# A change to a kernel

A Trainium2 kernel in raw Bass. Each change is traced through the code before it is run; then its result is given, and at the end why.

## The inputs

From the reference program:

~~~python
kernel_name = 'mk_adj_ffn_d1_adj_r2_bff4db'
_drawn_inputs = setup_inputs
def setup_inputs(seed: int=0):
    np.random.seed(seed)
    _w = jnp.asarray
    def _rec_inputs():
        import jax
        import jax.numpy as jnp
        _gk = jax.random.key(seed)
        x = -0.0002928 + 1 * jax.random.normal(jax.random.fold_in(_gk, 1), (64, 128, 128), jnp.float32)
        _w = (1.0 + jnp.arange(128, dtype=jnp.float32)) ** (-0.5)
        _w = _w / _w.mean()
        _pij = jnp.clip(0.03125 * _w[:, None] * _w[None, :], 0.0, 1.0)
        _a = jax.random.uniform(jax.random.fold_in(_gk, 2), (64, 128, 128)) < _pij
        adj = _a.astype(jnp.int32)
        return (x, adj)
    x, adj = _rec_inputs()
    def _L0_gnn_setup():
        import jax, jax.numpy as jnp
        import numpy as np
        ALPHA = 0.2
        NEG_BIG = -9000000000000000.0
        key = jax.random.key(seed)
        k1, k2, k3, k4 = jax.random.split(key, 4)
        B, N, Fin, Fout = (8, 1024, 128, 128)
        h = jax.random.normal(k1, (B, N, Fin), dtype=jnp.float32)
        adj = jax.random.randint(k2, (B, N, N), 0, 2, dtype=jnp.int32)
        gain = 1.414
        limW = gain * np.sqrt(6.0 / (Fin + Fout))
        W = jax.random.uniform(k3, (Fin, Fout), dtype=jnp.float32, minval=-limW, maxval=limW)
        lima = gain * np.sqrt(6.0 / (2 * Fout + 1))
        a = jax.random.uniform(k4, (2 * Fout, 1), dtype=jnp.float32, minval=-lima, maxval=lima)
        return {'h': h, 'adj': adj, 'W': W, 'a': a}
    _L0_gnn_all = _L0_gnn_setup()
    _L0_gnn_in = {k: v for k, v in _L0_gnn_all.items() if k in ('W', 'a')}
    del _L0_gnn_all
    def _L0_ffn_setup():
        import jax, jax.numpy as jnp
        import numpy as np
        D_MODEL = 128
        N_EXPERTS = 16
        HIDDEN = 256
        SCALE = 0.02
        key = jax.random.key(seed)
        ks = jax.random.split(key, 5)
        x = jax.random.normal(ks[0], (4, 4096, D_MODEL), dtype=jnp.float32)
        gate_w = jax.random.normal(ks[1], (D_MODEL, N_EXPERTS), dtype=jnp.float32) * SCALE
        gate_b = jnp.zeros((N_EXPERTS,), dtype=jnp.float32)
        w1 = jax.random.normal(ks[2], (N_EXPERTS, D_MODEL, HIDDEN), dtype=jnp.float32) * SCALE
        w2 = jax.random.normal(ks[3], (N_EXPERTS, D_MODEL, HIDDEN), dtype=jnp.float32) * SCALE
        w3 = jax.random.normal(ks[4], (N_EXPERTS, HIDDEN, D_MODEL), dtype=jnp.float32) * SCALE
        return {'x': x, 'gate_w': gate_w, 'gate_b': gate_b, 'w1': w1, 'w2': w2, 'w3': w3}
    _L0_ffn_all = _L0_ffn_setup()
    _L0_ffn_in = {k: v for k, v in _L0_ffn_all.items() if k in ('gate_w', 'gate_b', 'w1', 'w2', 'w3')}
    del _L0_ffn_all
    return {'x': x, 'adj': adj, 'L0_gnn_W': _L0_gnn_in['W'], 'L0_gnn_a': _L0_gnn_in['a'], 'L0_ffn_gate_w': _L0_ffn_in['gate_w'], 'L0_ffn_gate_b': _L0_ffn_in['gate_b'], 'L0_ffn_w1': _L0_ffn_in['w1'], 'L0_ffn_w2': _L0_ffn_in['w2'], 'L0_ffn_w3': _L0_ffn_in['w3']}
def setup_inputs(seed=0):
    import zlib
    import numpy as np
    out = dict(_drawn_inputs(seed))
    spreads = {'L0_ffn_gate_b': (0.0, 0.8)}
    factors = {'L0_ffn_gate_w': 8.0, 'L0_ffn_w1': 8.0, 'L0_ffn_w2': 8.0, 'L0_ffn_w3': 8.0}
    for name, (base, spread) in spreads.items():
        noise = np.random.default_rng([zlib.crc32(name.encode()), seed]).standard_normal(out[name].shape)
        drawn = base * np.exp(spread * noise) if base else spread * noise
        out[name] = jnp.asarray(drawn.astype(out[name].dtype))
    for name, factor in factors.items():
        out[name] = (out[name] * factor).astype(out[name].dtype)
    return out
~~~

## The kernel

This version passes the check below. Parts that the changes do not touch are left out, as marked.

~~~python
from contextlib import ExitStack
import concourse.bass as bass
from concourse import mybir
F32 = mybir.dt.float32
F32R = mybir.dt.float32r
F16 = mybir.dt.float16
BF16 = mybir.dt.bfloat16
I32 = mybir.dt.int32
U32 = mybir.dt.uint32
ALU = mybir.AluOpType
ACT = mybir.ActivationFunctionType
AX_X = mybir.AxisListType.X
P = 128
EPS = 1e-5
ALPHA = 0.2
NEG_BIG = -9000000000000000.0
def gnn_moe_kernel(nc, x, adj, gnn_w, gnn_a, gate_w, gate_b, w1, w2, w3, out):
    B, N, D = x.shape
    E, _, H = w1.shape
    assert N == P and D == P and H == 2 * P and E == 16
    Q = 4
    GROUPS = B // Q
    A = 4
    H_EARLY = 3
    PAYS = 4
    TOKENS = B * N
    K = 2
    REGION = TOKENS + P
    assert REGION % P == 0
    NOWHERE = K * TOKENS
    ROW = D + 4
    U = 28
    U_OWN = 16
    TILES = K * TOKENS // P + E - 1
    COUNT_BASE = REGION // P
    CHUNKS = 8
    C = B // CHUNKS
    PER_CHUNK = GROUPS // CHUNKS
    EARLY = 2
    SEGS = 2 + CHUNKS - 1 - EARLY
    EARLY_TILES = ((EARLY + 1) * C * P * K - E * (P - 1)) // P + 1
    HIDT_BY_ACT = 86
    RES = 3
    GATES_AT = 80
    RES_AT = (90, 90, 90, 106, 122, 138, TILES, TILES)
    ADD_AT = (86, 94, 102, 110, 118, 130, TILES + 3, TILES + 3)
    def last_tile_of(chunk):
        return -(-(chunk + 1) * C * P * K // P) + E - 2
    STORE_AT = tuple(a + C + 14 for a in ADD_AT)
    assert STORE_AT[CHUNKS - 4] < TILES <= STORE_AT[CHUNKS - 3] and RES_AT[CHUNKS - 3] < TILES == RES_AT[CHUNKS - 2]
    for c in range(CHUNKS):
        assert RES_AT[c] - U < ADD_AT[c]
        if c >= RES:
            assert ADD_AT[c - RES] + C <= ADD_AT[c]
    W3_BEHIND = 3
    R = 4
    rows_dram = nc.dram_tensor("dispatched_rows", [E * REGION + P, ROW], F32).ap()
    result_dram = nc.dram_tensor("expert_results", [K * TOKENS, D], F32).ap()
    ctx = ExitStack()
    with ctx:
        def sb(name, shape, dt):
            return ctx.enter_context(nc.sbuf_tensor(name, shape, dt))
        def sem(name):
            return ctx.enter_context(nc.semaphore(name))
        bank = [ctx.enter_context(nc.psum_tensor(f"bank{i}", [P, 512], F32)) for i in range(8)]
        hT_ps, z_ps, wh_ps, pT_ps, o_ps, h2T_ps, logit_ps, rank_ps = bank
        xT_ps, mlp_ps, gT_ps, y_ps = bank[0:2], bank[2:4], bank[4:6], bank[6:8]
        x_all = sb("x_all", [P, B * D], F32)
        W = 4 * H
        w12_split = sb("w12_split", [P, E * W], F32R)
# ... lines 71 to 73 left out
        before = sb("before", [P, P], F16)
        after = sb("after", [P, P], F16)
# ... lines 76 to 99 left out
        spare = sb("spare", [P, (U - U_OWN) * (ROW + D)], F32)
        h = spare[:, 0:Q * D]
        hT = spare[:, Q * D:Q * (D + N)]
        mask = spare[:, Q * (D + N):Q * (D + 2 * N)].bitcast(BF16).rearrange("p (s n) -> p s n", s=2)
        wh_at = (U - U_OWN) * ROW
        assert wh_at >= Q * (D + 2 * N) and wh_at + 2 * Q * D <= (U - U_OWN) * (ROW + D)
        wh = spare[:, wh_at:wh_at + 2 * Q * D].rearrange("p (s n) -> p s n", s=2)
        rows_spare = spare[:, 0:(U - U_OWN) * ROW].rearrange("p (u r) -> p u r", r=ROW)
        y_spare = spare[:, wh_at:(U - U_OWN) * (ROW + D)].rearrange("p (u r) -> p u r", r=D)
        work = sb("work", [P, 12 * Q * N], F32)
        assert 12 * Q * N == RES * K * C * D
        relu_z = work[:, 0 * Q * N:1 * Q * N]
        neg_e = work[:, 1 * Q * N:2 * Q * N]
        neg_max = sb("neg_max", [P, 2, Q], F32)
        prob = work[:, 2 * Q * N:3 * Q * N]
        row_sum = sb("row_sum", [P, 2, Q], F32)
        inv_sum = sb("inv_sum", [P, Q], F32)
        probT = work[:, 3 * Q * N:4 * Q * N]
        v1m = work[:, 4 * Q * N:5 * Q * N]
        exp_v = work[:, 5 * Q * N:6 * Q * N]
        pre = work[:, 6 * Q * N:7 * Q * N]
        pay = sb("pay", [P, PAYS, K, Q, ROW], F32)
        h2T = work[:, 7 * Q * N:8 * Q * N]
        adj_s = work[:, 8 * Q * N:12 * Q * N].bitcast(I32).rearrange("p (a n) -> p a n", a=A)
        top = sb("top", [P, Q, 8], F32)
        top_i = sb("top_i", [P, Q, 8], U32)
# ... lines 126 to 130 left out
        pos = sb("pos", [P, PAYS, K, Q], I32)
        gate = sb("gate", [P, K, B], F32)
        tanh_gap = sb("tanh_gap", [P, B], F32)
        end_i = sb("end_i", [P, E], I32)
        upto = sb("upto", [P, SEGS, E], F32)
        cnt_i = sb("cnt_i", [P, SEGS, E], I32)
        ntile_i = sb("ntile_i", [P, SEGS, E], I32)
        ntile = sb("ntile", [P, SEGS, E], F32)
        fresh = sb("fresh", [P, SEGS, E], F32)
        ones_e = sb("ones_e", [P, SEGS * E], F32)
        last_tile = sb("last_tile", [P, SEGS * E], F32)
        ahead = sb("ahead", [P, SEGS * E], F32)
        start_at = sb("start_at", [P, SEGS * E + 1], F32)
        jump = sb("jump", [P, SEGS * E], F32)
        passed = sb("passed", [P, 2, SEGS * E], F32)
        passed_jump = sb("passed_jump", [P, 2, SEGS * E], F32)
        n_passed = sb("n_passed", [P, 2], F32)
        jumped = sb("jumped", [P, 2], F32)
        n_passed_i = sb("n_passed_i", [P, 2], I32)
        row_f = sb("row_f", [P, 2], F32)
        table_e = sb("table_e", [P, 2], I32)
        table_r = sb("table_r", [P, 2], I32)
        full_i = sb("full_i", [P, E], I32)
        full = sb("full", [P, E], F32)
        full_end = sb("full_end", [P, E], F32)
        over = sb("over", [P, E], F32)
        over_full = sb("over_full", [P, E], F32)
        n_over = sb("n_over", [P, 1], F32)
# ... lines 159 to 168 left out
        y = sb("y", [P, U_OWN, D], F32)
        res = work[:, :].rearrange("p (s k n) -> p s k n", s=RES, k=K)
        x_in = [sem(f"x_in{i}") for i in range(A)]
        gnn_in = sem("gnn_in")
# ... lines 173 to 179 left out
        y_out = [sem(f"y_out{i}") for i in range(U)]
        res_in = [[sem(f"res_in{i}_{k}") for k in range(K)] for i in range(RES)]
        out_done = sem("out_done")
        pool_const = sem("pool_const")
        dve_const = sem("dve_const")
# ... lines 185 to 226 left out
        rank_of_done = sem("rank_of_done")
        rest_done = sem("rest_done")
        end_done = sem("end_done")
        tab_step = sem("tab_step")
# ... lines 231 to 240 left out
        hid_done = sem("hid_done")
        hidT_done = sem("hidT_done")
        hidT_copied = sem("hidT_copied")
        y_done = sem("y_done")
        y_copied = sem("y_copied")
        first_added = sem("first_added")
        sum_done = sem("sum_done")
        def wait(eng, s, value):
            if not isinstance(value, int) or value > 0:
                eng.wait_ge(s, value)
        def valid(n, end):
            return 0 <= n < end
        def iterations(body):
            for it in range(-2, GROUPS + 2):
                body(it, it % 2)
        def tiles(body, first):
            for n in range(first, TILES + W3_BEHIND):
                body(n)
        def rows_at(n, first, last):
            j = n % U
            return rows[:, j, first:last] if j < U_OWN else rows_spare[:, j - U_OWN, first:last]
        def y_at(n):
            j = n % U
            return y[:, j, :] if j < U_OWN else y_spare[:, j - U_OWN, :]
        def table_at(early, table, n):
            if n < EARLY_TILES:
                return early[n:n + 1, 0:1]
            return table[n % P:n % P + 1, n // P:n // P + 1]
        def slot_sent(g):
            return 16 * Q * (g // PAYS)
        def cols(t, g, n=Q * D):
            return t[:, bass.ds(g * n, n)]
        def fill_up(eng, first, end):
            ends = [eng.alloc_register(f"end{e}") for e in range(first, end)]
            eng.wait_ge(end_done, 1)
            eng.reg_load(ends, end_i[0:1, first:end])
            for reg in ends:
                row = eng.snap(reg, donate=True, min_val=0, max_val=E * REGION - P)
                eng.dma_start(rows_dram[bass.ds(row, P), :], zero_rows[:, :]).then_inc(filled, 16)
        block = ctx.enter_context(nc.Block())
        @block.sync
        def _(sp):
            x_v = x.rearrange("b n f -> n b f")
            adj_v = adj.rearrange("b n m -> n b m")
            def load_x(g):
                sp.dma_start(x_all[:, g * Q * D:(g + 1) * Q * D].rearrange("p (q f) -> p q f", q=Q),
                             x_v[:, g * Q:(g + 1) * Q, :]).then_inc(x_in[g % A], 16)
            def load_adj(g):
                wait(sp, mask_done, g - A + 1)
                sp.dma_start(adj_s[:, g % A, :].rearrange("p (q m) -> p q m", q=Q),
                             adj_v[:, g * Q:(g + 1) * Q, :]).then_inc(adj_in[g % A], 16)
            def load_weights(e):
                for k, w in enumerate((w1, w2)):
                    sp.dma_start(w12_split[:, e * W + (2 + k) * H:e * W + (3 + k) * H].bitcast(F32),
                                 w[e, :, :]).then_inc(w12_in[e % (E // 2)], 16)
                sp.dma_start(w3s[:, e * (2 * D):(e + 1) * (2 * D)].rearrange("p (c d) -> p c d", c=2),
                             w3[e, :, :].rearrange("(c p) d -> p c d", c=2)).then_inc(w3_in, 16)
            load_x(0)
            sp.dma_start(gw[:, :], gnn_w).then_inc(gnn_in, 16)
            sp.dma_start(a_col[:, :], gnn_a.rearrange("(k f) o -> f (k o)", k=2),
                         allow_slow_non_contiguous=True).then_inc(gnn_in, 16)
            load_adj(0)
# ... lines 303 to 307 left out
            load_adj(3)
            sp.dma_start(gate_ws[:, :], gate_w).then_inc(gate_in, 16)
            for q in range(Q):
                sp.dma_start(bias_row[:, q, :], gate_b.rearrange("(a e) -> a e", a=1)).then_inc(gate_in, 16)
            assert E == GROUPS
            for g in range(A, GROUPS):
                load_adj(g)
                load_x(g)
                load_weights(g - A)
            for e in range(E - A, E):
                load_weights(e)
            sp.wait_ge(pool_const, 1)
            sp.wait_ge(dve_const, 1)
            sp.dma_start(rows_dram[E * REGION:E * REGION + P, :], zero_rows[:, :]).then_inc(filled, 16)
            def load_rows(n):
                trip, j = divmod(n, U)
                if n == EARLY_TILES:
                    sp.wait_ge(table_done, 1)
                first = sp.value_load(table_at(early_r, table_r, n), min_val=0, max_val=E * REGION)
                if n == 0:
                    wait_scattered((EARLY + 1) * PER_CHUNK)
                if n == EARLY_TILES:
                    sp.wait_ge(filled, 16 * (E + 1))
                    wait_scattered(GROUPS)
                wait(sp, y_out[j], trip * 16)
                sp.dma_start(rows_at(n, 0, ROW), rows_dram[bass.ds(first, P), :]).then_inc(rows_in[j], 16)
            def wait_scattered(groups):
                for slot in range(PAYS):
                    for k in range(K):
                        sp.wait_ge(scattered[slot][k], 16 * Q * ((groups - 1 - slot) // PAYS + 1))
            res_v = result_dram.rearrange("(k n b) d -> n k b d", k=K, n=N)
            def wait_results(last):
                for j in range(U):
                    wait(sp, y_out[j], ((last - j) // U + 1) * 16)
            def load_results(c):
                wait_results(min(last_tile_of(max(c, EARLY)), TILES - 1))
                wait(sp, sum_done, c - RES + 1)
                for k in range(K):
                    sp.dma_start(res[:, c % RES, k, :].rearrange("p (b d) -> p b d", b=C),
                                 res_v[:, k, c * C:(c + 1) * C, :]).then_inc(res_in[c % RES][k], 16)
            out_v = out.rearrange("b n f -> n b f")
            def store(c):
                sp.wait_ge(sum_done, c + 1)
                sp.dma_start(out_v[:, c * C:(c + 1) * C, :],
                             x_all[:, c * C * D:(c + 1) * C * D].rearrange("p (b f) -> p b f", b=C)).then_inc(out_done, 16)
            sp.wait_ge(early_done, 1)
            for n in range(TILES):
                if n == U_OWN:
                    sp.wait_ge(wh_done, GROUPS)
                load_rows(n)
                if n == U - 1:
                    fill_up(sp, 0, E // 2)
                    fill_up(sp, E // 2, E)
                for c in range(CHUNKS):
                    if RES_AT[c] == n:
                        load_results(c)
                    if STORE_AT[c] == n:
                        store(c)
            store(CHUNKS - 3)
            load_results(CHUNKS - 2)
            store(CHUNKS - 2)
            load_results(CHUNKS - 1)
            store(CHUNKS - 1)
            sp.wait_ge(out_done, 16 * CHUNKS)
        @block.gpsimd
        def _(pool):
            nc.gpsimd.memset(ident[:, :], 0.0)
            nc.gpsimd.memset(ones_h[:, :], 1.0)
            nc.gpsimd.memset(after[:, :], 1.0)
            nc.gpsimd.memset(before[:, :], 1.0).then_inc(pool_const, 1)
            pool.wait_ge(pool_const, 1)
            nc.gpsimd.affine_select(out=ident[:, :], in_=ident[:, :], compare_op=ALU.not_equal, fill=1.0,
                                    base=0, pattern=[[-1, P]], channel_multiplier=1)
            nc.gpsimd.affine_select(out=before[:, :], in_=before[:, :], compare_op=ALU.is_gt, fill=0.0,
# ... lines 382 to 391 left out
            def scatter(g, slot):
                wait(pool, pos_done, g + 1)
                wait(pool, pay1_done, g + 1)
                for k in range(K):
                    for q in range(Q):
                        nc.gpsimd.indirect_dma_start(
                            out=rows_dram, out_offset=bass.IndirectOffsetOnAxis(
                                ap=pos[:, slot, k, q:q + 1].bitcast(U32), axis=0),
                            in_=pay[:, slot, k, q, :], in_offset=None,
                        ).then_inc(scattered[slot][k], 16)
            for g in range(GROUPS):
                scatter(g, g % PAYS)
            for n in range(TILES):
                pool.wait_ge(y_copied, n + 1)
                nc.gpsimd.indirect_dma_start(
# ... lines 407 to 411 left out
        def _(pe):
# ... lines 413 to 421 left out
            def normalised_transposed(g):
                pe.wait_ge(pay0_done, g + 1)
                wait(pe, h2T_copied, g)
                for q in range(Q):
                    last = nc.tensor.transpose(h2T_ps[:, q * N:(q + 1) * N], pay[:, g % PAYS, 0, q, 0:D], ident[:, :])
                last.then_inc(h2T_done, 1)
            def logits(g):
                if g == 0:
                    pe.wait_ge(gate_in, 16 * (1 + Q))
                pe.wait_ge(h2T_copied, g + 1)
                wait(pe, top_i_done, g)
                nc.tensor.matmul(logit_ps[:, 0:Q * E], ones_row[:, :], bias_row[:, :, :], start=True, stop=False,
                                 skip_group_check=True)
                for q in range(Q):
                    last = nc.tensor.matmul(logit_ps[:, q * E:(q + 1) * E], h2T[:, q * N:(q + 1) * N],
                                            gate_ws[:, :], start=False, stop=(q == Q - 1), skip_group_check=True)
                last.then_inc(logit_done, 1)
            def ranks(g):
                if g == 0:
                    nc.tensor.matmul(rank_ps[:, 0:Q * E], ones_h[:, :],
                                     count[:, :].unsqueeze(1).to_broadcast([P, Q, E]),
                                     start=True, stop=False, skip_group_check=True)
                pe.wait_ge(chosen_done, g + 1)
                nc.tensor.matmul(rank_ps[:, 0:Q * E], before[:, :], chosen_h[:, g % 2, :, :], start=False, stop=False,
                                 skip_group_check=True)
                for r in range(1, Q):
                    last = nc.tensor.matmul(rank_ps[:, r * E:Q * E], ones_h[:, :], chosen_h[:, g % 2, 0:Q - r, :],
                                            start=False, stop=(r == Q - 1), skip_group_check=True)
                last.then_inc(rank_done, 1)
            def rest_of_group(g):
                pe.wait_ge(rank_of_done, g + 1)
                last = nc.tensor.matmul(rank_ps[:, 0:Q * E], after[:, :], chosen_h[:, g % 2, :, :], start=False, stop=False,
                                        skip_group_check=True)
                for r in range(1, Q):
                    last = nc.tensor.matmul(rank_ps[:, 0:(Q - r) * E], ones_h[:, :], chosen_h[:, g % 2, r:Q, :],
                                            start=False, stop=(r == Q - 1), skip_group_check=True)
                last.then_inc(rest_done, 1)
            expert_reg = [pe.alloc_register(f"expert{j}") for j in range(16)]
            def load_expert(n):
                if n == EARLY_TILES:
                    pe.wait_ge(table_done, 1)
                pe.reg_load(expert_reg[n % 16], table_at(early_e, table_e, n))
            def expert(n):
                return pe.snap(expert_reg[n % 16], min_val=0, max_val=E - 1)
            def third_layer(n):
                w = w3s[:, bass.ds(expert(n) * (2 * D), 2 * D)]
                pe.wait_ge(hidT_copied, n + 1)
                if n == 0:
                    pe.wait_ge(top_i_done, GROUPS)
                if n == 1:
                    pe.wait_ge(end_done, 1)
                wait(pe, y_copied, n - 1)
                for c in range(2):
                    last = nc.tensor.matmul(y_ps[n % 2][:, 0:D], hidT[:, n % R, c * P:(c + 1) * P],
                                            w[:, c * D:(c + 1) * D], start=(c == 0), stop=(c == 1))
                last.then_inc(y_done, 1)
            def tile(step):
                n = step + 2
                if valid(n, TILES):
                    pe.wait_ge(rows_in[n % U], n // U * 16 + 16)
                    nc.tensor.transpose(xT_ps[n % 2][:, 0:P], rows_at(n, 0, D), ident[:, :]).then_inc(xT_done, 1)
                n = step - W3_BEHIND
                if 2 <= n < TILES:
                    third_layer(n)
                n = step - 1
                if valid(n, TILES):
                    pe.wait_ge(hid_done, n + 1)
                    if n == 1:
                        pe.wait_ge(h2T_copied, GROUPS)
                    for c in range(2):
                        last = nc.tensor.transpose(gT_ps[n % 2][:, c * P:(c + 1) * P],
                                                   hid[:, n % 2, c * P:(c + 1) * P], ident[:, :])
                    last.then_inc(hidT_done, 1)
                n = step + 1
                if valid(n, TILES):
                    w = w12_split[:, bass.ds(expert(n) * W, W)]
                    pe.wait_ge(xT_lo_done, n + 1)
                    for k, (rows_part, w_part) in enumerate(((xT_hi, 0), (xT_lo, 0), (xT_hi, 2 * H))):
                        last = nc.tensor.matmul(mlp_ps[n % 2][:, :], rows_part[:, n % 2, :], w[:, w_part:w_part + 2 * H],
                                                start=(k == 0), stop=(k == 2))
                    last.then_inc(mlp_done, 1)
                n = step + 2
                if valid(n, TILES) and n > 0:
                    load_expert(n)
# ... lines 506 to 586 left out
        def _(act):
# ... lines 588 to 592 left out
            def copy_transposed(g):
                act.wait_ge(h2T_done, g + 1)
                wait(act, logit_done, g)
                nc.scalar.activation(h2T[:, :], h2T_ps[:, :], ACT.Copy).then_inc(h2T_copied, 1)
            def tile(step):
                n = step
                if valid(n, TILES):
                    act.wait_ge(mlp_done, n + 1)
                    wait(act, hid_done, n - 1)
                    nc.scalar.activation(silu[:, n % 2, :], mlp_ps[n % 2][:, 0:H], ACT.Silu).then_inc(silu_done, 1)
                n = step + 2
                if valid(n, TILES):
                    act.wait_ge(xT_done, n + 1)
                    wait(act, mlp_done, n - 1)
                    nc.scalar.activation(xT_hi[:, n % 2, :], xT_ps[n % 2][:, 0:P], ACT.Copy).then_inc(xT_hi_done, 1)
                n = step - W3_BEHIND
                if valid(n, TILES):
                    act.wait_ge(y_done, n + 1)
                    wait(act, y_out[n % U], n // U * 16)
                    nc.scalar.activation(y_at(n), y_ps[n % 2][:, 0:D], ACT.Copy).then_inc(y_copied, 1)
                n = step - 1
                if HIDT_BY_ACT <= n < TILES:
                    if n == HIDT_BY_ACT:
                        act.wait_ge(hidT_copied, n)
                    act.wait_ge(hidT_done, n + 1)
                    wait(act, y_done, n - R + 1)
                    nc.scalar.activation(hidT[:, n % R, :], gT_ps[n % 2][:, 0:H], ACT.Copy).then_inc(hidT_copied, 1)
                if step == GATES_AT:
                    act.wait_ge(gap_done, GROUPS)
                    nc.scalar.activation(tanh_gap[:, :], gap[:, :], ACT.Tanh, scale=0.5).then_inc(gap_tanh, 1)
            def body(it, s):
# ... lines 624 to 686 left out
                if valid(g, GROUPS):
                    act.wait_ge(rstd_done, g + 5)
                    wait(act, scattered[g % PAYS][0], slot_sent(g))
                    for q in range(Q):
                        last = nc.scalar.activation(pay[:, g % PAYS, 0, q, 0:D], x_all[:, bass.ds(g * (Q * D) + q * D, D)],
                                                    ACT.Identity, bias=shift[:, q:q + 1], scale=rstd[:, q:q + 1])
                    last.then_inc(pay0_done, 1)
# ... lines 694 to 698 left out
        def _(dve):
# ... lines 700 to 702 left out
            nc.vector.memset(mv[:, :, :], 1.0)
            nc.vector.memset(pay[:, :, :, :, D + 1:ROW], 0.0)
            nc.vector.memset(zero_rows[:, 0:D], 0.0)
            nc.vector.memset(zero_rows[:, D:ROW].bitcast(I32), NOWHERE).then_inc(dve_const, 1)
            dve.wait_ge(pool_const, 2)
            nc.vector.tensor_copy(ident_b[:, :], ident[:, :])
            nc.vector.tensor_scalar(region_no[:, :], expert_no[:, :], float(REGION), None, ALU.mult)
            dve.wait_ge(gnn_in, 32)
            for k in range(2):
                last = nc.vector.tensor_copy(a_rep[:, k, :], a_col[:, k:k + 1].to_broadcast([P, P]))
            last.then_inc(a_spread, 1)
            def keep_count(c):
                dve.wait_ge(rest_done, (c + 1) * PER_CHUNK)
                if c == EARLY:
                    nc.vector.tensor_copy(upto[:, 0, :], rank_ps[:, 0:E])
                return nc.vector.tensor_copy(upto[:, 1 + c - EARLY, :], rank_ps[:, 0:E])
            def second_copy(g):
                dve.wait_ge(pay0_done, g + 1)
                wait(dve, scattered[g % PAYS][1], slot_sent(g))
                nc.vector.tensor_copy(pay[:, g % PAYS, 1, :, 0:D], pay[:, g % PAYS, 0, :, 0:D])
                nc.vector.tensor_copy(pay[:, g % PAYS, :, :, D].bitcast(I32), dest_all[:, :, bass.ds(g * Q, Q)])\
                    .then_inc(pay1_done, 1)
            def positions(g):
                dve.wait_ge(rank_done, g + 1)
                nc.vector.tensor_tensor(
                    rank_of[:, :, :, :],
                    rank_ps[:, 0:Q * E].rearrange("p (q e) -> p q e", q=Q).unsqueeze(1).to_broadcast([P, K, Q, E]),
                    chosen[:, :, :, :], ALU.mult).then_inc(rank_of_done, 1)
                dve.wait_ge(rank_of_done, g + 1)
                nc.vector.tensor_reduce(pos[:, g % PAYS, :, :], rank_of[:, :, :, :], AX_X, ALU.max).then_inc(pos_done, 1)
            def choices(g):
                dve.wait_ge(logit_done, g + 1)
                for q in range(Q):
                    last = nc.vector.max(top[:, q, :], logit_ps[:, q * E:(q + 1) * E])
                last.then_inc(top_done, 1)
                dve.wait_ge(top_done, g + 1)
                for q in range(Q):
                    last = nc.vector.max_index(top_i[:, q, :], top[:, q, :], logit_ps[:, q * E:(q + 1) * E])
                last.then_inc(top_i_done, 1)
                nc.vector.tensor_tensor(gap[:, g * Q:(g + 1) * Q], top[:, :, 1], top[:, :, 0], ALU.subtract)\
                    .then_inc(gap_done, 1)
                dve.wait_ge(top_i_done, g + 1)
                nc.vector.tensor_tensor(
                    chosen[:, :, :, :],
                    expert_no[:, :].unsqueeze(1).unsqueeze(1).to_broadcast([P, K, Q, E]),
                    top_i[:, :, 0:K].rearrange("p q k -> p k q").unsqueeze(3).to_broadcast([P, K, Q, E]),
                    ALU.is_equal).then_inc(each_chosen, 1)
                dve.wait_ge(each_chosen, g + 1)
                wait(dve, rank_done, g)
                nc.vector.tensor_tensor(chosen_h[:, g % 2, :, :], chosen[:, 0, :, :], chosen[:, 1, :, :], ALU.add)\
                    .then_inc(chosen_done, 1)
            def full_tiles():
                nc.vector.tensor_tensor(full_i[:, :], upto[:, 0, :], region_no[:, :], ALU.subtract).then_inc(early_step, 1)
                dve.wait_ge(early_step, 1)
                nc.vector.tensor_scalar(full_i[:, :], full_i[:, :], 7, None, ALU.arith_shift_right).then_inc(early_step, 1)
                dve.wait_ge(early_step, 2)
                nc.vector.tensor_copy(full[:, :], full_i[:, :]).then_inc(early_step, 1)
            def ends_of_full():
                dve.wait_ge(early_step, 3)
                nc.vector.tensor_tensor_scan(full_end[:, :], ones_e[:, 0:E], full[:, :], 0.0, ALU.mult, ALU.add)\
                    .then_inc(early_step, 1)
                dve.wait_ge(early_step, 4)
                nc.vector.tensor_tensor(over[:, :], tile_no[:, 0:1].to_broadcast([P, E]), full_end[:, :], ALU.is_ge)\
                    .then_inc(early_step, 1)
            def experts_over():
                dve.wait_ge(early_step, 5)
                nc.vector.tensor_tensor(over_full[:, :], over[:, :], full[:, :], ALU.mult)
                nc.vector.tensor_reduce(n_over[:, :], over[:, :], AX_X, ALU.add).then_inc(early_step, 1)
                dve.wait_ge(early_step, 6)
                nc.vector.tensor_reduce(n_skip[:, :], over_full[:, :], AX_X, ALU.add)
                nc.vector.tensor_scalar(over_row[:, :], n_over[:, :], float(REGION), None, ALU.mult)
                nc.vector.tensor_copy(early_e[:, :], n_over[:, :]).then_inc(early_step, 1)
            def early_rows():
                dve.wait_ge(early_step, 7)
                nc.vector.tensor_tensor(n_skip[:, :], tile_no[:, 0:1], n_skip[:, :], ALU.subtract).then_inc(early_step, 1)
                dve.wait_ge(early_step, 8)
                nc.vector.scalar_tensor_tensor(early_r[:, :], n_skip[:, :], float(P), over_row[:, :], ALU.mult, ALU.add)\
                    .then_inc(early_done, 1)
            def gates():
                dve.wait_ge(gap_tanh, 1)
                nc.vector.tensor_scalar(gate[:, 0, :], tanh_gap[:, :], -0.5, 0.5, ALU.mult, ALU.add)
                nc.vector.tensor_scalar(gate[:, 1, :], tanh_gap[:, :], 0.5, 0.5, ALU.mult, ALU.add).then_inc(gate_done, 1)
            def add_result(c, i):
                k, b = divmod(i, C)
                if b == 0:
                    dve.wait_ge(res_in[c % RES][k], c // RES * 16 + 16)
                    if k == 1:
                        dve.wait_ge(first_added, c + 1)
                xb = x_all[:, (c * C + b) * D:(c * C + b + 1) * D]
                added = nc.vector.scalar_tensor_tensor(xb, res[:, c % RES, k, b * D:(b + 1) * D],
                                                       gate[:, k, c * C + b:c * C + b + 1], xb, ALU.mult, ALU.add)
                if b == C - 1:
                    added.then_inc(first_added if k == 0 else sum_done, 1)
            def tile(step):
                n = step
                if valid(n, TILES):
                    dve.wait_ge(silu_done, n + 1)
                    wait(dve, hidT_done, n - 1)
                    nc.vector.tensor_tensor(hid[:, n % 2, :], silu[:, n % 2, :], mlp_ps[n % 2][:, H:2 * H], ALU.mult)\
                        .then_inc(hid_done, 1)
                n = step - 1
                if valid(n, HIDT_BY_ACT):
                    dve.wait_ge(hidT_done, n + 1)
                    wait(dve, y_done, n - R + 1)
                    nc.vector.tensor_copy(hidT[:, n % R, :], gT_ps[n % 2][:, 0:H]).then_inc(hidT_copied, 1)
                n = step + 2
                if valid(n, TILES):
                    dve.wait_ge(xT_hi_done, n + 1)
                    nc.vector.tensor_tensor(xT_lo[:, n % 2, :], xT_ps[n % 2][:, 0:P], xT_hi[:, n % 2, :].bitcast(F32),
                                            ALU.subtract).then_inc(xT_lo_done, 1)
                if step == GATES_AT + 2:
                    gates()
                if step == ADD_AT[0]:
                    dve.wait_ge(gate_done, 1)
                for c in range(CHUNKS):
                    if ADD_AT[c] <= step < ADD_AT[c] + C:
                        for i in range(K):
                            add_result(c, (step - ADD_AT[c]) * K + i)
            def body(it, s):
                early = it == GROUPS - 1
# ... lines 823 to 825 left out
                if valid(g, GROUPS):
                    xg = cols(x_all, g)
                    dve.wait_ge(prob_done, g + 1)
                    nc.vector.reciprocal(inv_sum[:, :], row_sum[:, s, :]).then_inc(inv_done, 1)
# ... lines 830 to 832 left out
                    nc.vector.tensor_tensor(v1m[:, :].rearrange("p (q d) -> p q d", q=Q),
                                            o_ps[:, :].rearrange("p (q d) -> p q d", q=Q),
                                            inv_sum[:, :].unsqueeze(2).to_broadcast([P, Q, D]),
                                            ALU.mult).then_inc(v_done, 1)
                m = it + 1
                if valid(m, GROUPS):
                    dve.wait_ge(adj_in[m % A], m // A * 16 + 16)
                    wait(dve, z_done, m - 1)
                    nc.vector.tensor_scalar(mask[:, 1 - s, :], adj_s[:, m % A, :], 0, NEG_BIG, ALU.is_le, ALU.mult)\
                        .then_inc(mask_done, 1)
                    if m < H_EARLY:
                        dve.wait_ge(rstd_done, m + 1)
                        wait(dve, hT_done, m)
                    for q in range(Q if m < H_EARLY else 0):
                        last = nc.vector.tensor_scalar(h[:, q * D:(q + 1) * D],
                                                       x_all[:, m * (Q * D) + q * D:m * (Q * D) + (q + 1) * D],
                                                       rstd[:, Q + q:Q + q + 1], shift[:, Q + q:Q + q + 1],
                                                       ALU.mult, ALU.add)
                    if m < H_EARLY:
                        last.then_inc(h_done, 1)
                if early:
                    full_tiles()
                if valid(g, GROUPS):
                    dve.wait_ge(v_done, g + 1)
                    nc.vector.scalar_tensor_tensor(pre[:, :], v1m[:, :], -1.0, xg, ALU.max, ALU.add).then_inc(pre_done, 1)
                g = it - 3
                if valid(g, GROUPS):
                    second_copy(g)
                g = it - 2
                if valid(g, GROUPS):
                    dve.wait_ge(exp_done, g + 1)
                    dve.wait_ge(pre_done, g + 1)
                    nc.vector.scalar_tensor_tensor(xg, exp_v[:, :], 1.0, pre[:, :], ALU.min, ALU.add)\
                        .then_inc(x2_done, 1)
                if early:
# ... lines 868 to 871 left out
                if valid(n, GROUPS):
                    dve.wait_ge(x_in[n % A], n // A * 16 + 16)
                    wait(dve, stats_done, n)
                    for q in range(Q):
                        last = nc.vector.bn_stats(x_stats[:, q, :], x_all[:, bass.ds(n * (Q * D) + q * D, D)])
                    last.then_inc(x_stats_done, 1)
                if valid(g, GROUPS):
                    wait(dve, x2_done, g + 1)
                    for q in range(Q):
                        last = nc.vector.bn_stats(x2_stats[:, q, :], x_all[:, bass.ds(g * (Q * D) + q * D, D)])
                    last.then_inc(x2_stats_done, 1)
                if last_turn:
# ... lines 884 to 894 left out
                    for q in range(Q):
                        last = nc.vector.bn_aggr(mv[:, q, :], x2_stats[:, q, :])
                    last.then_inc(stats_done, 1)
                if early:
                    experts_over()
                    early_rows()
                g = it - 3
                if valid(g, GROUPS):
                    dve.wait_ge(logit_done, g + 1)
                    for q in range(Q):
                        last = nc.vector.max(top[:, q, :], logit_ps[:, q * E:(q + 1) * E])
                    last.then_inc(top_done, 1)
                    if g % PER_CHUNK == 0 and g // PER_CHUNK > EARLY:
                        keep_count(g // PER_CHUNK - 1)
                    wait(dve, top_done, g + 1)
                    for q in range(Q):
                        last = nc.vector.max_index(top_i[:, q, :], top[:, q, :], logit_ps[:, q * E:(q + 1) * E])
                    last.then_inc(top_i_done, 1)
                if newton:
                    dve.wait_ge(rs_done, it + 3)
                    nc.vector.scalar_tensor_tensor(rs1[:, :], mv[:, :, 1], EPS, rs0[:, :], ALU.add, ALU.mult)\
                        .then_inc(newton_step, 1)
                if valid(g, GROUPS):
                    dve.wait_ge(top_i_done, g + 1)
                    nc.vector.tensor_tensor(
                        chosen[:, :, :, :],
# ... lines 921 to 923 left out
                if newton:
                    dve.wait_ge(newton_step, 3 * (it + 2) + 1)
                    nc.vector.scalar_tensor_tensor(rs2[:, :], rs1[:, :], -0.5, rs0[:, :], ALU.mult, ALU.mult)\
                        .then_inc(newton_step, 1)
                if valid(g, GROUPS):
                    nc.vector.tensor_tensor(gap[:, bass.ds(g * Q, Q)], top[:, :, 1], top[:, :, 0], ALU.subtract)\
                        .then_inc(gap_done, 1)
                if newton:
                    dve.wait_ge(newton_step, 3 * (it + 2) + 2)
                    wait(dve, pay0_done, it - 2)
                    if valid(it + 1, GROUPS):
                        wait(dve, h_done, it + 2)
                    nc.vector.scalar_tensor_tensor(rstd[:, :], rs2[:, :], 1.5, rs0[:, :], ALU.add, ALU.mult)\
                        .then_inc(newton_step, 1)
                if valid(g, GROUPS):
                    dve.wait_ge(each_chosen, g + 1)
                    wait(dve, rank_done, g)
                    nc.vector.tensor_tensor(chosen_h[:, g % 2, :, :], chosen[:, 0, :, :], chosen[:, 1, :, :], ALU.add)\
                        .then_inc(chosen_done, 1)
                if newton:
                    dve.wait_ge(newton_step, 3 * (it + 2) + 3)
                    nc.vector.scalar_tensor_tensor(shift[:, :], mv[:, :, 0], -1.0, rstd[:, :], ALU.mult, ALU.mult)\
                        .then_inc(rstd_done, 1)
                g = it
                if valid(g, GROUPS):
                    wait(dve, relu_done, g + 1)
                    wait(dve, prob_done, g)
                    for q in range(Q):
                        last = nc.vector.tensor_tensor_reduce(
                            neg_e[:, q * N:(q + 1) * N], z_ps[:, q * N:(q + 1) * N], relu_z[:, q * N:(q + 1) * N],
                            -ALPHA, 3.0e38, ALU.add, ALU.min, neg_max[:, s, q:q + 1])
                    last.then_inc(e_done, 1)
                e = it - 1
# ... lines 957 to 967 left out
            def counts_final():
                keep_count(CHUNKS - 1)
                nc.vector.tensor_copy(end_i[:, :], rank_ps[:, 0:E]).then_inc(end_done, 1)
            region_b = region_no[:, :].unsqueeze(1).to_broadcast([P, SEGS, E])
            def tile_counts():
                dve.wait_ge(end_done, 1)
                nc.vector.tensor_tensor(cnt_i[:, 0, :], upto[:, 0, :], region_no[:, :], ALU.subtract)
                nc.vector.scalar_tensor_tensor(cnt_i[:, 1:SEGS, :], upto[:, 1:SEGS, :], float(P - 1), region_b[:, 1:SEGS, :],
                                               ALU.add, ALU.subtract).then_inc(tab_step, 1)
                dve.wait_ge(tab_step, 1)
                nc.vector.tensor_scalar(ntile_i[:, :, :], cnt_i[:, :, :], 7, None, ALU.arith_shift_right).then_inc(tab_step, 1)
            def tile_segments():
                dve.wait_ge(tab_step, 2)
                nc.vector.tensor_copy(ntile[:, :, :], ntile_i[:, :, :]).then_inc(tab_step, 1)
                dve.wait_ge(tab_step, 3)
                nc.vector.tensor_copy(fresh[:, 0, :], ntile[:, 0, :])
                nc.vector.tensor_tensor(fresh[:, 1:SEGS, :], ntile[:, 1:SEGS, :], ntile[:, 0:SEGS - 1, :],
                                        ALU.subtract).then_inc(tab_step, 1)
            def segment_ends():
                dve.wait_ge(tab_step, 4)
                nc.vector.tensor_tensor_scan(last_tile[:, :], ones_e[:, :], fresh[:, :, :].rearrange("p c e -> p (c e)"), 0.0,
                                             ALU.mult, ALU.add).then_inc(tab_step, 1)
            def segments_passed():
                dve.wait_ge(tab_step, 5)
                nc.vector.tensor_tensor(passed[:, :, :], tile_no[:, :].unsqueeze(2).to_broadcast([P, 2, SEGS * E]),
                                        last_tile[:, :].unsqueeze(1).to_broadcast([P, 2, SEGS * E]), ALU.is_ge)
                nc.vector.tensor_tensor(ahead[:, :], ntile[:, :, :].rearrange("p c e -> p (c e)"), last_tile[:, :],
                                        ALU.subtract).then_inc(tab_step, 1)
            def segment_starts():
                dve.wait_ge(tab_step, 6)
                nc.vector.tensor_scalar(start_at[:, SEGS * E:SEGS * E + 1], last_tile[:, SEGS * E - 1:SEGS * E],
                                        -float(P), float(E * REGION), ALU.mult, ALU.add)
                nc.vector.scalar_tensor_tensor(start_at[:, 0:SEGS * E].rearrange("p (c e) -> p c e", c=SEGS),
                                               ahead[:, :].rearrange("p (c e) -> p c e", c=SEGS), float(P), region_b,
                                               ALU.mult, ALU.add).then_inc(tab_step, 1)
            def experts_of_tiles():
                nc.vector.tensor_reduce(n_passed[:, :], passed[:, :, :], AX_X, ALU.add)
                dve.wait_ge(tab_step, 7)
                nc.vector.tensor_tensor(jump[:, :], start_at[:, 1:SEGS * E + 1], start_at[:, 0:SEGS * E], ALU.subtract)\
                    .then_inc(tab_step, 1)
            def jumps_passed():
                dve.wait_ge(tab_step, 8)
                nc.vector.tensor_copy(n_passed_i[:, :], n_passed[:, :])
                nc.vector.tensor_tensor(passed_jump[:, :, :], passed[:, :, :],
                                        jump[:, :].unsqueeze(1).to_broadcast([P, 2, SEGS * E]), ALU.mult).then_inc(tab_step, 1)
            def jump_sums():
                dve.wait_ge(tab_step, 9)
                nc.vector.tensor_scalar(table_e[:, :], n_passed_i[:, :], E - 1, None, ALU.bitwise_and)
                nc.vector.tensor_reduce(jumped[:, :], passed_jump[:, :, :], AX_X, ALU.add).then_inc(tab_step, 1)
            def rows_of_tiles():
                dve.wait_ge(tab_step, 10)
                nc.vector.scalar_tensor_tensor(row_f[:, :], tile_no[:, :], float(P), jumped[:, :], ALU.mult, ALU.add)\
                    .then_inc(tab_step, 1)
                dve.wait_ge(tab_step, 11)
                nc.vector.tensor_scalar(table_r[:, :], row_f[:, :], float(E * REGION), None, ALU.min).then_inc(table_done, 1)
# ... lines 1023 to 1039 left out
            segment_starts()
            tile(10)
            experts_of_tiles()
            tile(11)
            jumps_passed()
            tile(12)
            jump_sums()
            tile(13)
            rows_of_tiles()
            tiles(tile, 14)
            for c in range(CHUNKS):
                if ADD_AT[c] >= TILES + W3_BEHIND:
                    for i in range(K * C):
                        add_result(c, i)
_INS = ["x", "adj", "L0_gnn_W", "L0_gnn_a", "L0_ffn_gate_w", "L0_ffn_gate_b", "L0_ffn_w1", "L0_ffn_w2", "L0_ffn_w3"]
def kernel(**inputs):
    import numpy as np
    import concourse.bacc as bacc
    from concourse.bass_utils import run_bass_kernel_spmd
    nc = bacc.Bacc("TRN2", target_bir_lowering=False, num_devices=1)
    arrays, args = {}, []
    for name in _INS:
        a = np.ascontiguousarray(inputs[name])
        arrays[f"in_{name}"] = a
        args.append(nc.dram_tensor(f"in_{name}", a.shape, mybir.dt.from_np(a.dtype), kind="ExternalInput").ap())
    x = arrays["in_x"]
    args.append(nc.dram_tensor("out", x.shape, mybir.dt.from_np(x.dtype), kind="ExternalOutput").ap())
    gnn_moe_kernel(nc, *args)
    r = run_bass_kernel_spmd(nc, [arrays], core_ids=[0])
    return r.results[0]["out"]
~~~

## The check

Each version is built for the chip and then run in the instruction-level simulator with its race detector on. The run must end, and the outputs must be finite and agree with the reference within bounds. A version can fail by a data race, a semaphore race, a deadlock, NaN or inf, wrong values, a read of memory that it has not written, or a refusal by the build. The simulator fills memory that was never written with NaN and refuses most reads of bytes that still belong to an earlier tile. The race detector takes semaphore waits and drains, with what follows from them, as order. Queue order serves between TensorE's matmuls and transposes, except in the row-tile case below; on another engine it does not order a compute instruction's write after an earlier compute instruction's read, whatever the distance. It also counts as data races, when nothing orders them, two engines on one PSUM bank and 32-partition quadrant, reads included; two matmuls from different row tiles of one tiling mode into one bank and quadrant; and two Pool instructions in which different Q7 cores both read or both write the same 16 partitions, the cores being counted from each operand's start partition. A wait on an engine's compute instruction covers its earlier compute instructions. Most reads of SBUF or PSUM bytes last written under another tensor's name are refused, padding included.

## Change 1, to the kernel above

~~~diff
--- before.py
+++ after.py
@@ -33,21 +33,24 @@
     U_OWN = 16
     TILES = K * TOKENS // P + E - 1
     COUNT_BASE = REGION // P
-    CHUNKS = 8
-    C = B // CHUNKS
-    PER_CHUNK = GROUPS // CHUNKS
+    ENDS = (8, 16, 24, 32, 40, 48, 56, 60, 64)
+    CHUNKS = len(ENDS)
+    STARTS = (0,) + ENDS[:-1]
+    C = 8
+    assert all(e % Q == 0 and e - b <= C for b, e in zip(STARTS, ENDS))
     EARLY = 2
     SEGS = 2 + CHUNKS - 1 - EARLY
-    EARLY_TILES = ((EARLY + 1) * C * P * K - E * (P - 1)) // P + 1
+    EARLY_GROUPS = ENDS[EARLY] // Q
+    EARLY_TILES = (ENDS[EARLY] * P * K - E * (P - 1)) // P + 1
     HIDT_BY_ACT = 86
     RES = 3
     GATES_AT = 80
-    RES_AT = (90, 90, 90, 106, 122, 138, TILES, TILES)
-    ADD_AT = (86, 94, 102, 110, 118, 130, TILES + 3, TILES + 3)
+    RES_AT = (90, 90, 90, 106, 122, 138, TILES, TILES, TILES)
+    ADD_AT = (92, 100, 108, 116, 124, 134, TILES + 3, TILES + 3, TILES + 3)
     def last_tile_of(chunk):
-        return -(-(chunk + 1) * C * P * K // P) + E - 2
-    STORE_AT = tuple(a + C + 14 for a in ADD_AT)
-    assert STORE_AT[CHUNKS - 4] < TILES <= STORE_AT[CHUNKS - 3] and RES_AT[CHUNKS - 3] < TILES == RES_AT[CHUNKS - 2]
+        return ENDS[chunk] * K + E - 2
+    STORE_AT = tuple(a + C + 10 for a in ADD_AT)
+    assert STORE_AT[4] < TILES <= STORE_AT[5] and RES_AT[5] < TILES == RES_AT[6]
     for c in range(CHUNKS):
         assert RES_AT[c] - U < ADD_AT[c]
         if c >= RES:
@@ -109,6 +112,9 @@
         work = sb("work", [P, 12 * Q * N], F32)
         assert 12 * Q * N == RES * K * C * D
         relu_z = work[:, 0 * Q * N:1 * Q * N]
+        assert 4 * SEGS * E <= Q * N
+        passed = work[:, 0:2 * SEGS * E].rearrange("p (a n) -> p a n", a=2)
+        passed_jump = work[:, 2 * SEGS * E:4 * SEGS * E].rearrange("p (a n) -> p a n", a=2)
         neg_e = work[:, 1 * Q * N:2 * Q * N]
         neg_max = sb("neg_max", [P, 2, Q], F32)
         prob = work[:, 2 * Q * N:3 * Q * N]
@@ -142,8 +148,6 @@
         ahead = sb("ahead", [P, SEGS * E], F32)
         start_at = sb("start_at", [P, SEGS * E + 1], F32)
         jump = sb("jump", [P, SEGS * E], F32)
-        passed = sb("passed", [P, 2, SEGS * E], F32)
-        passed_jump = sb("passed_jump", [P, 2, SEGS * E], F32)
         n_passed = sb("n_passed", [P, 2], F32)
         jumped = sb("jumped", [P, 2], F32)
         n_passed_i = sb("n_passed_i", [P, 2], I32)
@@ -250,6 +254,8 @@
                 eng.wait_ge(s, value)
         def valid(n, end):
             return 0 <= n < end
+        def blocks(c):
+            return ENDS[c] - STARTS[c]
         def iterations(body):
             for it in range(-2, GROUPS + 2):
                 body(it, it % 2)
@@ -325,7 +331,7 @@
                     sp.wait_ge(table_done, 1)
                 first = sp.value_load(table_at(early_r, table_r, n), min_val=0, max_val=E * REGION)
                 if n == 0:
-                    wait_scattered((EARLY + 1) * PER_CHUNK)
+                    wait_scattered(EARLY_GROUPS)
                 if n == EARLY_TILES:
                     sp.wait_ge(filled, 16 * (E + 1))
                     wait_scattered(GROUPS)
@@ -343,13 +349,13 @@
                 wait_results(min(last_tile_of(max(c, EARLY)), TILES - 1))
                 wait(sp, sum_done, c - RES + 1)
                 for k in range(K):
-                    sp.dma_start(res[:, c % RES, k, :].rearrange("p (b d) -> p b d", b=C),
-                                 res_v[:, k, c * C:(c + 1) * C, :]).then_inc(res_in[c % RES][k], 16)
+                    sp.dma_start(res[:, c % RES, k, 0:blocks(c) * D].rearrange("p (b d) -> p b d", b=blocks(c)),
+                                 res_v[:, k, STARTS[c]:ENDS[c], :]).then_inc(res_in[c % RES][k], 16)
             out_v = out.rearrange("b n f -> n b f")
             def store(c):
                 sp.wait_ge(sum_done, c + 1)
-                sp.dma_start(out_v[:, c * C:(c + 1) * C, :],
-                             x_all[:, c * C * D:(c + 1) * C * D].rearrange("p (b f) -> p b f", b=C)).then_inc(out_done, 16)
+                sp.dma_start(out_v[:, STARTS[c]:ENDS[c], :],
+                             x_all[:, STARTS[c] * D:ENDS[c] * D].rearrange("p (b f) -> p b f", b=blocks(c))).then_inc(out_done, 16)
             sp.wait_ge(early_done, 1)
             for n in range(TILES):
                 if n == U_OWN:
@@ -363,10 +369,9 @@
                         load_results(c)
                     if STORE_AT[c] == n:
                         store(c)
-            store(CHUNKS - 3)
-            load_results(CHUNKS - 2)
-            store(CHUNKS - 2)
-            load_results(CHUNKS - 1)
+            for c in range(6, CHUNKS):
+                load_results(c)
+                store(c - 1)
             store(CHUNKS - 1)
             sp.wait_ge(out_done, 16 * CHUNKS)
         @block.gpsimd
@@ -712,7 +717,7 @@
                 last = nc.vector.tensor_copy(a_rep[:, k, :], a_col[:, k:k + 1].to_broadcast([P, P]))
             last.then_inc(a_spread, 1)
             def keep_count(c):
-                dve.wait_ge(rest_done, (c + 1) * PER_CHUNK)
+                dve.wait_ge(rest_done, ENDS[c] // Q)
                 if c == EARLY:
                     nc.vector.tensor_copy(upto[:, 0, :], rank_ps[:, 0:E])
                 return nc.vector.tensor_copy(upto[:, 1 + c - EARLY, :], rank_ps[:, 0:E])
@@ -783,15 +788,16 @@
                 nc.vector.tensor_scalar(gate[:, 0, :], tanh_gap[:, :], -0.5, 0.5, ALU.mult, ALU.add)
                 nc.vector.tensor_scalar(gate[:, 1, :], tanh_gap[:, :], 0.5, 0.5, ALU.mult, ALU.add).then_inc(gate_done, 1)
             def add_result(c, i):
-                k, b = divmod(i, C)
+                k, b = divmod(i, blocks(c))
+                at = STARTS[c] + b
                 if b == 0:
                     dve.wait_ge(res_in[c % RES][k], c // RES * 16 + 16)
                     if k == 1:
                         dve.wait_ge(first_added, c + 1)
-                xb = x_all[:, (c * C + b) * D:(c * C + b + 1) * D]
+                xb = x_all[:, at * D:(at + 1) * D]
                 added = nc.vector.scalar_tensor_tensor(xb, res[:, c % RES, k, b * D:(b + 1) * D],
-                                                       gate[:, k, c * C + b:c * C + b + 1], xb, ALU.mult, ALU.add)
-                if b == C - 1:
+                                                       gate[:, k, at:at + 1], xb, ALU.mult, ALU.add)
+                if b == blocks(c) - 1:
                     added.then_inc(first_added if k == 0 else sum_done, 1)
             def tile(step):
                 n = step
@@ -904,8 +910,8 @@
                     for q in range(Q):
                         last = nc.vector.max(top[:, q, :], logit_ps[:, q * E:(q + 1) * E])
                     last.then_inc(top_done, 1)
-                    if g % PER_CHUNK == 0 and g // PER_CHUNK > EARLY:
-                        keep_count(g // PER_CHUNK - 1)
+                    if g * Q in ENDS[EARLY:]:
+                        keep_count(ENDS.index(g * Q))
                     wait(dve, top_done, g + 1)
                     for q in range(Q):
                         last = nc.vector.max_index(top_i[:, q, :], top[:, q, :], logit_ps[:, q * E:(q + 1) * E])
@@ -1049,7 +1055,7 @@
             tiles(tile, 14)
             for c in range(CHUNKS):
                 if ADD_AT[c] >= TILES + W3_BEHIND:
-                    for i in range(K * C):
+                    for i in range(K * blocks(c)):
                         add_result(c, i)
 _INS = ["x", "adj", "L0_gnn_W", "L0_gnn_a", "L0_ffn_gate_w", "L0_ffn_gate_b", "L0_ffn_w1", "L0_ffn_w2", "L0_ffn_w3"]
 def kernel(**inputs):
~~~

### Trace

1. The hunks in order.
 - Constants: `ENDS` replaces equal chunks. `CHUNKS` 8→9, `SEGS` 7→8, and `EARLY_TILES`, `ADD_AT`, `RES_AT`, `STORE_AT` and `last_tile_of` are rewritten.
 - `passed` and `passed_jump` move into `work[:, 0:512]`, over `relu_z`; their own tensors go.
 - `blocks(c)` is new.
 - SP: `wait_scattered(EARLY_GROUPS)`; the ranges of `load_results` and `store`; the tail loop over 6, 7, 8.
 - DVE: the wait in `keep_count`, the indices in `add_result`, the condition for `keep_count` in `body`, and the final add loop.

2. Constants. B=64, GROUPS=16, TILES=128+15=143.
 - `EARLY_GROUPS`=24//4=6, as 3*2 before. `EARLY_TILES`=(6144-2032)//128+1=33, unchanged.
 - `STORE_AT`=(110,118,126,134,142,152,...). The asserts 142<143<=152 and 138<143==143 hold.
 - `ADD_AT[c-RES]+C<=ADD_AT[c]`: 100<=116, 108<=124, 116<=134, 124<=146, 132<=146, 142<=146. All hold, and `RES_AT[c]-U<ADD_AT[c]` holds too (115<146 at the end).

3. Is `last_tile_of` still an upper bound? Ceiling tiles through a chunk number at most floor((ENDS*256+16*127)/128)=2*ENDS+15, so the last index is 2*ENDS+14, which is what it returns. For chunks 6, 7, 8 this gives 126, 134, 142. The bound is right, provided the segment counts in `upto` are right.

4. Does `passed` in `work` fit and stay apart from its neighbours?
 - 4*8*16=512<=Q*N=512; `neg_e` begins at 512. It fits exactly.
 - Earlier DVE reads of `relu_z` are the `tensor_tensor_reduce` instructions ending in `e_done`. Queue order alone would not cover a DVE write after them. DVE later waits `prob_done` up to g+1=16. The ACT line that waits on `e_done` before producing the probabilities is left out, but those use `neg_e` and `neg_max`, so the chain is the data chain itself.
 - The later writer is the DMA into `res` slot 0, columns 0..2047, issued at n=90. SP passed `sp.wait_ge(table_done, 1)` at n=33, and `table_done` follows the last read of `passed_jump` through `tab_step` 10 and 11. Closed.
 - Inside DVE: `passed` is written before the `ahead` instruction that takes `tab_step` to 6, and `segment_starts` waits for 6 before `experts_of_tiles` reduces it. `passed_jump` is covered by `tab_step` 9. Closed.

5. Can the SP loop and DVE block each other?
 - n=90: `load_results(0..2)` wait for tiles through 62; DVE needs them at steps 92, 100, 108.
 - n=106: `load_results(3)` waits `sum_done`>=1, reached at DVE step 99, which needs tile 101 at most. Rows through 106 have been issued.
 - n=122: `sum_done`>=2 from step 107. n=138: `sum_done`>=3 from step 115, and tiles through 110.
 - DVE stops at step 134 on `res_in[2]` until SP reaches 138. `load_rows(138)` needs the `y_out` of tile 110, from step 113, so SP gets there.
 - Stores: 110 needs step 99, 118 needs 107, 126 needs 115, 134 needs 123, 142 needs 131. No cycle.
 - Tail: `load_results(6)` needs `sum_done` 4; `store(5)` needs 6, from step 141; `load_results(7)` needs 5; `store(6)` needs 7; `load_results(8)` needs 6; then `store(7)` and `store(8)`. `out_done` reaches 16*9. No cycle.

6. Are the short chunks indexed right? Chunk 7 has STARTS=56, ENDS=60, `blocks`=4. `res[:, 1, k, 0:512]` is loaded, `add_result` runs i=0..7 with `divmod(i, 4)`, and `at`=56..59. `added.then_inc` fires at b==3. `res_in[1][k]` is expected at 7//3*16+16=48, the third load of that slot (chunks 1, 4, 7). Chunk 8 uses slot 2 likewise. `ADD_AT`=146>=143+3 sends chunks 6, 7, 8 to the final loop. Consistent.

7. Who writes every row of `upto`? It has SEGS=8 rows. `keep_count(c)` writes row 1+c-EARLY: c=2..8 should fill rows 1..7, and c=2 also row 0.
 - In `body`: `if g * Q in ENDS[EARLY:]: keep_count(ENDS.index(g * Q))`, under the preceding `g = it - 3`. `iterations` runs `range(-2, GROUPS + 2)`, so it is at most 17 and g at most 14.
 - g=6 (24) gives c=2, row 1. g=8 gives c=3, row 2. g=10 gives row 3, g=12 row 4, and g=14 (56) c=6, row 5.
 - The boundary 60 needs g=15, hence it=18. That trip does not exist.
 - `counts_final` calls `keep_count(CHUNKS - 1)`=`keep_count(8)`, row 7.
 - Row 6, for c=7, has no printed writer.

8. Could group 15 take another path that keeps the count? The function `choices(g)` repeats the max, max_index, gap and chosen work for a group outside `body`; it fits group 15, and it holds no `keep_count`. The calls around lines 1023 to 1039 are left out, but the diff does not alter them. In the earlier version the `body` calls gave c=2..6 (g=6,8,10,12,14) and `counts_final` gave c=7, so all seven rows were filled and no further call was needed. A count at 60 would also have to fall after group 14's `rest_done` and before group 15's `ranks` matmuls write `rank_ps`; no changed line does this.

9. Who reads row 6? `tile_counts` reads `upto[:, 1:SEGS, :]` in the `scalar_tensor_tensor` into `cnt_i[:, 1:SEGS, :]`. That covers rows 1..7, so columns 96..111 of the flat tensor are read without a write. `upto` is its own `sb` tensor, and no printed memset touches it. The bytes are the simulator's NaN fill. The read is on every schedule, before the tile table exists; garbage would then spread to `ntile`, `fresh`, `last_tile`, `table_e` and `table_r`.

10. Remaining places. `keep_count(6)` at g=14 waits `rest_done`>=56//4=14, the old value; `keep_count(8)` waits 16. Operand kinds are unchanged. The enlarged segment tensors add one row each while 1792 bytes of `passed` tensors leave, so space is no issue.

11. Weighing. The move into `work`, the SP schedule and the short-chunk indices all close. The missing `keep_count(7)` is certain on every schedule, and its read in `tile_counts` comes before any result depends on it. NaN downstream or wrong tile tables would be only its consequences. The forecast is a read of never-written SBUF in `upto` row 6; the residual doubt is the left-out call lines and whether the report is worded as NaN.

Verdict before the run: it reads memory that it has not written, or goes out of bounds (chance of passing: 5 in 100).

### Result

The version read memory that it had not written, or went out of bounds.

~~~text
RuntimeError: Attempt to read data for sbuf tensor upto (id: 54) accessed memory that's partially uninitialized
~~~

## Trying a fix

Steps 7 to 9 found this: `upto` is the tensor that the message names, and row 6 belongs to the absent `keep_count(7)`. The copy must fall between `rest_of_group(14)` and `ranks(15)`; `choices(15)`, just before `chosen_done` reaches 16, supplies that place.

~~~diff
--- before.py
+++ after.py
@@ -755,4 +755,6 @@
                 dve.wait_ge(each_chosen, g + 1)
                 wait(dve, rank_done, g)
+                if g * Q in ENDS[EARLY:]:
+                    keep_count(ENDS.index(g * Q))
                 nc.vector.tensor_tensor(chosen_h[:, g % 2, :, :], chosen[:, 0, :, :], chosen[:, 1, :, :], ALU.add)\
                     .then_inc(chosen_done, 1)
~~~

`keep_count(7)` waits for `rest_done` 15 and fills row 6; `ranks(15)` waits for the later `chosen_done`, so PE cannot overwrite the bank first. The single `chosen` buffer already forces `positions(14)` ahead of `choices(15)`. The new risk is a deadlock if left-out PE calls issue `rest_of_group(14)` behind later DVE work, which is unlikely. A second fault in the new chunk schedule, hidden until now, is the other doubt. Chance of passing: 87 in 100.

The patched version passed the check.

The run confirms the cause and that `choices` serves group 15 without a deadlock; the patched version was not run on a chip. The patch cures the fault and keeps the whole change. It makes DVE wait for `rest_done` 15 before `chosen_done`. The copy might also stand after `top_done` in `choices`, as `body` has it; it too depends on the left-out order of the PE calls. The try's order of the PE calls rested on left-out lines.

## Why change 1 failed

The rule is the check's own: memory must be written before it is read. Before the change, the ends with a count in `body` went up to 56 and the last one, 64, was left to `counts_final`, so no end fell on group 15, whose choices `body` does not reach. A chip would be harmed too (not run): by the code, whatever bytes lie in the empty row become `ntile`, `fresh`, `table_e` and `table_r`, so experts and rows of tiles could be wrong.

The trace in hindsight. The forecast before the run of change 1 was right. Step 7 decided it and step 9 followed the empty row to its reader; both hold. Step 8 rested on left-out lines for the calls of `choices`; the pass of the patched version bears out that group 15 goes through it. Step 4 also leaned on left-out ACT lines for the order after the `relu_z` reads. The refusal came as an uninitialized read, not as NaN. The patched version keeps the move of `passed` into `work`, the short chunks and the new SP schedule, so steps 4 to 6 were right to close them as far as the check goes.

To carry over. When equal chunks become a list of uneven ends, enumerate every end against the trips that record it, including the last group handled outside the loop, and match each row that a later instruction reads to a call that writes it.
